# A change to a kernel

A Trainium2 kernel in raw Bass. Each change is traced through the code before it is run; then its result is given, and at the end why.

## The inputs

The reference program's inputs, by name, type and shape:

~~~text
x: float32 [3125, 16]
src: int32 [103125]
dst: int32 [103125]
edge_attr_13: float32 [103125, 13]
edge_type_8: int32 [103125]
L0_gnn_edge_emb: float32 [8, 256]
L0_gnn_w_ih: float32 [48, 16]
L0_gnn_w_hh: float32 [48, 16]
L0_gnn_b_ih: float32 [48]
L0_gnn_b_hh: float32 [48]
L1_gnn_fnet_w1: float32 [13, 32]
L1_gnn_fnet_b1: float32 [32]
L1_gnn_fnet_w2: float32 [32, 256]
L1_gnn_fnet_b2: float32 [256]
L1_gnn_gru_w_ih: float32 [48, 16]
L1_gnn_gru_w_hh: float32 [48, 16]
L1_gnn_gru_b_ih: float32 [48]
L1_gnn_gru_b_hh: float32 [48]
L2_gnn_W1: float32 [8, 16, 16]
L2_gnn_root1: float32 [16, 16]
L2_gnn_b1: float32 [16]
L2_gnn_W2: float32 [8, 16, 16]
L2_gnn_root2: float32 [16, 16]
L2_gnn_b2: float32 [16]
L3_gnn_W1: float32 [16, 64]
L3_gnn_b1: float32 [64]
L3_gnn_W2: float32 [64, 64]
L3_gnn_b2: float32 [64]
L3_gnn_W3: float32 [64, 16]
L3_gnn_b3: float32 [16]
~~~

## The kernel

This version passes the check below. Parts that the changes do not touch are left out, as marked.

~~~python
import concourse.bass as bass
from concourse import mybir
from contextlib import ExitStack
P = 128
N = 3125
E = 103125
F = 16
R = 8
A = 13
H1 = 32
H3 = 64
Q = 25
PN = N // Q
C = 24
NI = 17
J = 2 * NI * C
EP = P * J
ZROW = EP
G = 4
NG = C // G
MATVEC_GROUPS = 2
HI, LO = 98, 32
S = 9
PARTS = ((0, 9), (9, 8), (17, 8))
CX = 16
ROUND = 1.5 * 2 ** 23
KT = 102
T = 5
GRU = 4 * F
# ... lines 30 to 36 stand in the diff
    ACT = mybir.ActivationFunctionType
    X = mybir.AxisListType.X
    ctx = ExitStack()
    with ctx:
        def sb(name, shape, dt=f32):
            return ctx.enter_context(nc.sbuf_tensor(name, shape, dt))
        def sem(name):
            return ctx.enter_context(nc.semaphore(name))
        table16 = nc.dram_tensor("table16", (N, F), f32).ap()
        tableR = nc.dram_tensor("tableR", (N * R, F), f32).ap()
        table64 = nc.dram_tensor("table64", (N, H3), f32).ap()
        sums16 = nc.dram_tensor("sums16", (EP + 1, F), f32).ap()
        sums64 = nc.dram_tensor("sums64", (EP + 1, H3), f32).ap()
        counts = nc.dram_tensor("counts", (HI * LO,), f32).ap()
        keys = nc.dram_tensor("keys", (J, P), f16).ap()
# ... lines 52 to 56 left out
        typed = sb("typed", [P, J], i32)
        keeps = sb("keeps", [P, 2 * NI, F, 1 + C], bf16)
        norm = sb("norm", [P, J])
# ... lines 60 to 62 left out
        run2 = sb("run2", [P, 2, H3 * (1 + C)])
        flat2 = sb("flat2", [P, 2, C * H3])
# ... lines 65 to 74 left out
        hot_src = [hot_src2[:, h, :].bitcast(f8) for h in range(2)]
        pick = sb("pick", [P, CX, S])
        rmask = sb("rmask", [P, CX, R])
        attr2 = sb("attr2", [P, 2, C * P])
        hid = [attr2[0:3 * H1 + 1, h, 0:C * P // 2].bitcast(bf16) for h in range(2)]
# ... lines 80 to 86 stand in the diff
        ones = sb("ones", [P, P])
        hi_i = sb("hi_i", [P, HI], bf16)
        lo_i = sb("lo_i", [P, LO], bf16)
        pn_i = sb("pn_i", [P, PN])
        q_i = sb("q_i", [P, Q])
        part_i = sb("part_i", [P, 3])
        carry_p = sb("carry_p", [P, PN])
# ... lines 94 to 99 stand in the diff
        zero_b = sb("zero_b", [P, HI], bf16)
        dhi = sb("dhi", [P, J], bf16)
        dlo = sb("dlo", [P, J], bf16)
        def part(buf, n):
            return buf[:, :, :].rearrange("p a b -> p (a b)")[:, n * J:(n + 1) * J]
# ... lines 105 to 110 left out
        hot_hi = [hot[h][:, 0:C * HI].rearrange("p (c n) -> p c n", c=C) for h in range(2)]
        hot_lo = [hot[h][:, C * HI:C * (HI + LO)].rearrange("p (c n) -> p c n", c=C) for h in range(2)]
# ... lines 113 to 126 left out
        def by_slot(name, n, k=1):
            whole = sb(name, [P, k * Q * n])
# ... lines 129 to 146 stand in the diff
        wn23 = sb("wn23", [3 * H1 + 1, 3, F * F], bf16)
        wg1 = sb("wg1", [2 * F + 2, GRU])
        wr1 = sb("wr1", [F + 1, TAB + F])
        wr2 = sb("wr2", [F + 1, TAB + F])
        wc1 = sb("wc1", [F + 1, H3])
        wc2 = sb("wc2", [H3 + 1, H3])
        wc3 = sb("wc3", [H3, F])
# ... lines 154 to 165 stand in the diff
        keys_ps = ps[0:KT, 0:1024].rearrange("a (k e) -> a k e", e=P)
        def slots_ps(p, g):
# ... lines 168 to 174 stand in the diff
        s_const = sem("s_const")
# ... lines 176 to 182 stand in the diff
        s_endidx = sem("s_endidx")
        s_out_in, s_out = sem("s_out_in"), sem("s_out")
# ... lines 185 to 192 left out
        e_x3 = sem("e_x3")
        e_hot = [sem(f"e_hot{h}") for h in range(2)]
# ... lines 195 to 200 left out
        e_attr = [sem(f"e_attr{h}") for h in range(2)]
        e_hid_in = [sem(f"e_hid_in{h}") for h in range(2)]
        e_hid_ps = sem("e_hid_ps")
        e_hid = sem("e_hid")
# ... lines 205 to 209 left out
        k_b = [sem(f"k_b{h}") for h in range(2)]
        k_hot = sem("k_hot")
        k_stored = [sem(f"k_stored{h}") for h in range(2)]
        NB = 2 * NI
        class Pass:
            def __init__(self, table, index, sums, width, kind, gx, groups, before, typed_w=None):
                self.table, self.index, self.sums, self.width = table, index, sums, width
                self.kind, self.gx, self.ng, self.typed_w = kind, gx, groups, typed_w
# ... lines 218 to 238 stand in the diff
                     (tableR, typed, sums16, F, "norm", 3, 5, 2),
                     (table16, src, sums16, F, "plain", 4, 4, None),
                     (table64, src, sums64, H3, "plain", 4, 0, None),
                     (table16, src, sums16, F, "plain", 4, 4, None)):
            PASSES.append(Pass(*args[:7], PASSES[-1] if PASSES else None, args[7]))
        hist_in, hist_used = sem("hist_in"), sem("hist_used")
# ... lines 245 to 257 left out
        def steps(eng, count, body):
            body(0, True, False)
            with eng.Fori(1, count - 1) as t:
                body(t, False, False)
            body(count - 1, False, True)
# ... lines 263 to 266 left out
        def _(sp):
            sp.dma_start(x[:, :, :].rearrange("p q f -> p (q f)"),
                         x_in.rearrange("(p q) f -> p (q f)", q=Q)).then_inc(s_x, 16)
            sp.dma_start(wt[:, :], w_type).then_inc(s_x, 16)
            window = bass.AP(tensor=dst_in.tensor, offset=0, ap=[[J, P], [1, J + 2]])
# ... lines 272 to 290 stand in the diff
            def turn(first):
                if not first:
                    sp.sem_inc(s_turn["sp"], 1)
            def hot_load(p, b, h):
                sp.dma_start(hot_src2[:, h, 0:p.cx * 3 * P // 2],
                             hots[bass.ds(b, 1), :, (CX - p.cx) * 3 * P // 2:].rearrange("b p n -> p (b n)")).then_inc(e_hot[h], 16)
            def keys_load(b, h):
                at = keys.rearrange("j e -> (j e)")
                fro = at[bass.ds(b * (C * P) + (C - CX) * P, CX * P)].rearrange("(a n) -> a n", a=1)
                sp.dma_start(keys_b[h], fro.broadcast_to([P, CX * P])).then_inc(k_b[h], 16)
            def edge_pass(p):
                w = p.width
                sums = p.sums[0:EP, :].rearrange("(p j) f -> p (j f)", p=P)
# ... lines 304 to 321 stand in the diff
                        if p.kind == "matvec" and not final:
                            sp.wait_ge(e_w, t * (2 * NG) + (p.net_at + (h + 1) * NG))
# ... lines 324 to 337 stand in the diff
                                attr_load(t * 2 + (h + 2), h)
                            sp.wait_ge(e_hid3, t * 2 + (h + 1))
                            turn(first)
                            for k in range(4):
                                sp.dma_start(
                                    hiddens[bass.ds(t * 2 + h, 1), :, :, k, :].rearrange("b d i n -> (b i) d n"),
                                    hid3[h][k * H1:(k + 1) * H1, :, :]).then_inc(e_hid_stored[h], 16)
                        sp.wait_ge(e_flat, t * 2 + (p.blocks + h + 1))
                        sp.dma_start(sums[:, bass.ds((t * 2 + h) * (C * w), C * w)],
                                     flat[h][:, 0:C * w]).then_inc(e_stored[h], 16)
                steps(sp, NI, body)
                if p.number == 0:
                    for h in range(2):
                        sp.wait_ge(k_stored[h], 16 * NI)
                        sp.wait_ge(e_hid_stored[h], 64 * NI)
# ... lines 353 to 358 left out
            sp.dma_start(counts.rearrange("(a b) -> a b", b=LO), cnt[:, :]).then_inc(s_cnt, 16)
# ... lines 360 to 368 left out
            sp.wait_ge(s_zero, 32)
# ... lines 370 to 379 stand in the diff
                               pattern=[[1, P]], channel_multiplier=-1).then_inc(s_const, 1)
            pool.affine_select(out=above[:, :], in_=ones[:, :], compare_op=ALU.is_gt, fill=0.0, base=0,
                               pattern=[[-1, P]], channel_multiplier=1).then_inc(s_const, 1)
            pool.iota(hi_i[:, :], pattern=[[1, HI]], base=0, channel_multiplier=0,
                      allow_small_or_imprecise_dtypes=True).then_inc(s_const, 1)
            pool.iota(lo_i[:, :], pattern=[[1, LO]], base=0, channel_multiplier=0,
                      allow_small_or_imprecise_dtypes=True).then_inc(s_const, 1)
            pool.iota(pn_i[:, :], pattern=[[1, PN]], base=0, channel_multiplier=0,
                      allow_small_or_imprecise_dtypes=True).then_inc(s_const, 1)
            pool.iota(q_i[:, :], pattern=[[1, Q]], base=0, channel_multiplier=0,
                      allow_small_or_imprecise_dtypes=True).then_inc(s_const, 1)
            pool.iota(part_i[:, :], pattern=[[P, 3]], base=0, channel_multiplier=1,
                      allow_small_or_imprecise_dtypes=True).then_inc(s_const, 1)
            for p in PASSES:
                pool.wait_ge(s_tab, 16 * (p.number + 1))
                def body(t, first, final):
                    for h in range(2):
                        pool.wait_ge(e_slots, t * 2 + (p.blocks + h + 1))
                        if not first:
                            pool.sem_inc(s_turn["pool"], 1)
                        for c in range(p.cp):
                            pool.indirect_dma_start(
                                out=rows[h][:, c, 0:p.width], out_offset=None, in_=p.table[:, :],
                                in_offset=bass.IndirectOffsetOnAxis(ap=slot[h][:, c:c + 1], axis=0)
                            ).then_inc(e_got[h], 16)
# ... lines 405 to 408 left out
                for h in range(2):
                    pool.wait_ge(e_stored[h], 16 * (p.steps + NI))
# ... lines 411 to 416 left out
        def _(act):
# ... lines 418 to 422 left out
            def edge_pass(p):
                w = p.width
                def body(t, first, final):
                    for h in range(2):
                        if p.number == 0:
# ... lines 428 to 434 stand in the diff
                                n = p.type_at + h * p.ng + g
                                act.wait_ge(e_turned, t * (2 * p.ng) + (n + 1))
# ... lines 437 to 443 stand in the diff
                            act.wait_ge(e_stored[h], (t + p.steps) * 16)
                        nc.scalar.activation(
                            flat[h][:, 0:C * w].rearrange("p (j f) -> p f j", f=w),
                            run[h][:, 0:w, 1:1 + C], ACT.Copy).then_inc(e_flat, 1)
                steps(act, NI, body)
            def product(l):
                def body(g, first, final):
                    act.wait_ge(l_turned, g + (l.at + 1))
                    if not first:
                        act.wait_ge(l_made, g + l.at)
                    nc.scalar.activation(lt5[0:l.k, :, :], tr_ps[0:l.k, 0:T, 0:PN], ACT.Copy).then_inc(l_left, 1)
                steps(act, T, body)
            def root():
                activate(col[:, 1, :], col[:, 0, :], ACT.Sqrt)
            def gru(l):
# ... lines 459 to 469 stand in the diff
            root()
            edge_pass(PASSES[1])
            gru(L_gru[1])
            edge_pass(PASSES[2])
# ... lines 474 to 484 left out
            edge_pass(PASSES[6])
            product(L_gcn[1])
            product(L_gcn[2])
            edge_pass(PASSES[7])
# ... lines 489 to 495 stand in the diff
                    if not first:
                        pe.sem_inc(s_turn["pe"], 1)
                    for k in range(T):
                        i = nc.tensor.transpose(tr_ps[0:l.k, k, 0:PN], st5[:, k, 0:l.k], ident[0:PN, 0:PN])
                    i.then_inc(l_turned, 1)
                    pe.wait_ge(l_left, g + (l.at + 1))
                    if not first:
                        pe.sem_inc(s_turn["pe"], 1)
                        pe.wait_ge(l_copied, g + l.at)
                        pe.sem_inc(s_turn["pe"], 1)
                    for k in range(T):
                        i = nc.tensor.matmul(lin_ps[:, k, 0:l.n], lt5[0:l.k, k, :], l.w[:, :],
                                             start=True, stop=True)
                    i.then_inc(l_made, 1)
                steps(pe, T, body)
            def carries(p):
                pe.wait_ge(e_last, p.number + 1)
# ... lines 513 to 517 left out
                i.then_inc(e_carried, 1)
# ... lines 519 to 562 stand in the diff
                                                 start=(k == 0), stop=(k == 8), skip_group_check=True)
                            k += 1
# ... lines 565 to 570 stand in the diff
                    if h == 0:
                        picks(p, t, 1, g, first)
                    elif not final:
                        picks(p, t + 1, 0, g, first)
                def typed_part(t, h, g, first):
                    n = h * p.ng + g
                    pe.wait_ge(e_by_type, t * (2 * p.ng) + (p.type_at + n + 1))
                    turn(first)
                    if reused(t, p.type_at + n, 2):
                        pe.wait_ge(e_left, t * (2 * p.ng) + (p.type_at + n - 1))
# ... lines 581 to 587 stand in the diff
                    pe.wait_ge(e_left, t * (2 * p.ng) + (p.type_at + n + 1))
# ... lines 589 to 595 stand in the diff
                    n = p.net_at + h * NG + g
                    if g == 0:
                        pe.wait_ge(e_hid_in[h], (t + (p.attr_at + 1)) * 16)
                        turn(first)
# ... lines 600 to 602 left out
                    for c in range(G):
                        at = (g * G + c) * P
                        for d in range(3):
                            i = nc.tensor.matmul(edge_w[g % 2][:, c * F * F:(c + 1) * F * F], hid[h][:, at:at + P],
                                                 wn23[:, d, :], start=(d == 0), stop=(d == 2), skip_group_check=True)
# ... lines 608 to 613 stand in the diff
                                    next_picks(t, h, g // 2, first, final)
                                edge_matrices(t, h, g, first)
                        else:
                            for g in range(p.ng):
                                next_picks(t, h, g, first, final)
                                if p.is_typed:
                                    typed_part(t, h, g, first)
                                    if g:
                                        typed_product(t, h, g - 1, first)
# ... lines 623 to 628 stand in the diff
            for k in range(J // KT):
                i = nc.tensor.transpose(keys_ps[:, k, :], src_p[:, k * KT:(k + 1) * KT], ident[:, :])
            i.then_inc(k_out, 1)
            for n in range(2):
                pe.wait_ge(s_rows_in, n + 1)
                nc.tensor.matmul(misc_ps[:, 0:P], spread[:, :], ident[:, :], start=True,
                                 stop=True).then_inc(s_rows, 1)
            pe.wait_ge(s_rows_in, 3)
# ... lines 637 to 645 stand in the diff
            carries(PASSES[0])
            product(L_gru[0])
            for k in (1, 2):
                pick_pass(PASSES[k])
                carries(PASSES[k])
# ... lines 651 to 666 left out
        def _(dve):
# ... lines 668 to 684 left out
            def chained_steps(count, body):
                at = chain["n"]
# ... lines 687 to 701 left out
            def product(l, bias=True):
                def body(g, first, final):
                    if not first:
                        dve.wait_ge(l_turned, g + l.at)
                    V.tensor_scalar(st5[:, :, 0:l.k], state[:, bass.ds(g * T, T), 0:l.k], 1.0, None,
                                    ALU.mult).then_inc(l_staged, 1)
                    dve.wait_ge(l_made, g + (l.at + 1))
                    V.tensor_scalar(lin[:, bass.ds(g * T, T), 0:l.n], lin_ps[:, 0:T, 0:l.n], 1.0, None,
                                    ALU.mult).then_inc(l_copied, 1)
                steps(dve, T, body)
                dve.wait_ge(l_copied, l.at + T)
# ... lines 713 to 715 left out
            def masks(p, b):
                at = b * C + p.cp
# ... lines 718 to 726 left out
            def pick_mult(p, t, h, g, u):
                n = h * p.ng + g
                c0 = g * p.gx
                o = products(p, u)[:, 0:p.gx * S * F].rearrange("p (c q f) -> p c q f", c=p.gx, q=S)
                dve.wait_ge(e_picks, t * (2 * p.ng) + (p.pick_at + n + 1))
# ... lines 732 to 734 left out
            def pick_sum(p, t, h, g, u):
                n = h * p.ng + g
                c0 = p.cp + g * p.gx
                dve.wait_ge(e_picked, t * (2 * p.ng) + (p.pick_at + n + 1))
                sums_of[u] = mark(V.tensor_reduce(
                    rows[h][:, c0:c0 + p.gx, 0:F],
                    prods[u % 3][:, 0:p.gx * S * F].rearrange("p (c q f) -> p c f q", c=p.gx, q=S), X, ALU.add))
            def spread_types(p, t, h, g, u):
                n = h * p.ng + g
                c0 = g * p.gx
# ... lines 745 to 751 stand in the diff
            def pick_block(p, t, h):
                for g in range(p.ng):
# ... lines 754 to 759 left out
                if p.is_typed:
                    spread_types(p, t, h, p.ng - 2, p.ng - 2)
                    spread_types(p, t, h, p.ng - 1, p.ng - 1)
                    dve.wait_ge(e_by_type, t * (2 * p.ng) + (p.type_at + (h + 1) * p.ng))
# ... lines 764 to 775 left out
            def edge_pass(p, extra=None):
# ... lines 777 to 783 left out
                def body(t, first, final):
                    for h in range(2):
                        nt, nh = (t, 1) if h == 0 else (t + 1, 0)
                        more = p.ng and not (final and h == 1)
# ... lines 788 to 797 left out
                        if p.cp:
                            dve.wait_ge(e_got[h], t * (16 * p.cp) + (p.got_at + 16 * p.cp))
                        cols = C
# ... lines 801 to 811 stand in the diff
                        elif p.kind == "norm":
                            link(V.tensor_tensor(
                                m[:, 0:w, 1:1 + cols], rows[h][:, 0:cols, 0:w].rearrange("p j f -> p f j"),
                                norm[:, bass.ds((t * 2 + h) * C, cols)].unsqueeze(1).broadcast_to([P, w, cols]), ALU.mult))
# ... lines 816 to 847 left out
                V.tensor_tensor(msg2[:, 0, 0:Q * w].rearrange("p (q f) -> p q f", f=w),
                                run[1][:, 0:w, C].unsqueeze(1).broadcast_to([P, Q, w]),
                                carry_q[:, :].unsqueeze(2).broadcast_to([P, Q, w]), ALU.mult).then_inc(e_last, 1)
            def split(v):
                left = v
                for d in range(3):
                    link(V.tensor_copy(x3[:, d, :, :], left))
                    if d < 2:
                        link(V.tensor_tensor(x3r[:, :, :], left, x3[:, d, :, :], ALU.subtract))
                        left = x3r[:, :, :]
                dve.sem_inc(e_x3, 1)
# ... lines 859 to 863 left out
            def node_sums(p, o):
                w = p.width
                dve.wait_ge(e_ends, 16 * Q * (p.number + 1))
                dve.wait_ge(e_carried, p.number + 1)
# ... lines 868 to 871 left out
            def inverse_root():
                dve.sem_inc(s_act_in, 1)
# ... lines 874 to 888 left out
            def gru(l, h_in, h_out):
# ... lines 890 to 892 left out
                dve.sem_inc(s_act_in, 1)
# ... lines 894 to 901 left out
            dve.wait_ge(s_x, 32)
# ... lines 903 to 910 stand in the diff
            link(V.tensor_scalar(srcf, slot_of[:, :], float(PARTS[2][0]), None, ALU.is_ge))
            for behind, (q0, _), (q1, _) in ((src_t, *PARTS[0:2]), (srcf, *PARTS[1:3])):
                link(V.scalar_tensor_tensor(src_p, behind, float(P), src_p, ALU.mult, ALU.add))
                link(V.scalar_tensor_tensor(slot_of[:, :], behind, float(q0 - q1), slot_of[:, :], ALU.mult, ALU.add))
            dve.sem_inc(k_in, 1)
# ... lines 916 to 951 left out
            dve.sem_inc(s_rows_in, 1)
            dve.wait_ge(s_rows, 3)
            link(V.tensor_copy(carry2[:, :, :], misc_ps[:, 256:256 + 2 * R].rearrange("p (a r) -> p a r", a=2)))
            for r in range(R):
                link(V.tensor_scalar(fwd[:, :], mfirst[:, :], carry2[:, 0, r:r + 1], None, ALU.mult))
                link(V.scalar_tensor_tensor(fwd[:, :], mlast[:, :], carry2[:, 1, r:r + 1], fwd[:, :], ALU.mult, ALU.add))
                link(V.scalar_tensor_tensor(fwd[:, :], typ[:, :], float(r), fwd[:, :], ALU.is_equal, ALU.mult))
# ... lines 959 to 980 stand in the diff
                for d in range(3):
                    i = V.tensor_copy(hid3[h][:, d, :], relu)
                    if d < 2:
# ... lines 984 to 990 stand in the diff
            link(V.tensor_tensor_scan(cum[:, :], ones[0:PN, 0:Q], deg[:, :], 0.0, ALU.mult, ALU.add))
            dve.sem_inc(s_rows_in, 1)
# ... lines 993 to 1001 left out
            inverse_root()
# ... lines 1003 to 1009 stand in the diff
            link(V.tensor_tensor(wn2r[:, :], wn2r[:, :], wn23[:, 1, :], ALU.subtract))
            link(V.tensor_copy(wn23[:, 2, :], wn2r[:, :]))
            x_, y_, lin_ = x[:, :, :], y[:, :, :], lin[:, :, :]
# ... lines 1013 to 1017 left out
            dve.sem_inc(s_tab_in, 1)
            split(x_)
            for k, h_in in ((1, x_), (2, y_)):
# ... lines 1021 to 1024 left out
                if k == 1:
                    dve.sem_inc(s_tab_in, 1)
# ... lines 1027 to 1030 left out
            for k in range(2):
# ... lines 1032 to 1034 left out
                dve.sem_inc(s_tab_in, 1)
# ... lines 1036 to 1042 left out
            dve.sem_inc(s_act_in, 1)
            activated()
            link(V.tensor_reduce(col[:, 0, :], tmp2[:, :, 0:F], X, ALU.add))
            dve.sem_inc(s_act_in, 1)
# ... lines 1047 to 1051 left out
            dve.sem_inc(s_tab_in, 1)
# ... lines 1053 to 1060 left out
            dve.sem_inc(s_tab_in, 1)
# ... lines 1062 to 1069 left out
            dve.sem_inc(s_tab_in, 1)
# ... lines 1071 to 1077 left out
            dve.sem_inc(s_out_in, 1)
def kernel(**inputs):
# ... lines 1080 to 1100 left out
    def by_out(w):
        return w.reshape(-1, F, F).transpose(0, 2, 1).reshape(-1, F * F)
    attr = np.concatenate([a["edge_attr_13"], np.zeros((pad, A), np.float32)])
    arrays = {
        "x": a["x"],
# ... lines 1106 to 1112 stand in the diff
        "b_net1": np.concatenate([a["L1_gnn_fnet_b1"]] * 4).reshape(P, 1),
        "w_net2": by_out(np.concatenate([a["L1_gnn_fnet_w2"]] * 3 + [a["L1_gnn_fnet_b2"][None]])),
# ... lines 1115 to 1120 stand in the diff
        "w_gcn2": np.concatenate([a["L3_gnn_W2"], a["L3_gnn_b2"][None]]),
        "w_gcn3": a["L3_gnn_W3"],
        "b_gcn3": a["L3_gnn_b3"],
# ... lines 1124 to 1126 left out
    args = [nc.dram_tensor(k, v.shape, mybir.dt.from_np(v.dtype), kind="ExternalInput").ap() for k, v in arrays.items()]
# ... lines 1128 to 1130 left out
~~~

## The check

Each version is built for the chip and then run in the instruction-level simulator with its race detector on. The run must end, and the outputs must be finite and agree with the reference within bounds. A version can fail by a data race, a semaphore race, a deadlock, NaN or inf, wrong values, a read of memory that it has not written, or a refusal by the build. The simulator fills memory that was never written with NaN and refuses most reads of bytes that still belong to an earlier tile. The race detector takes semaphore waits and drains, with what follows from them, as order. Queue order serves between TensorE's matmuls and transposes, except in the row-tile case below; on another engine it does not order a compute instruction's write after an earlier compute instruction's read, whatever the distance. It also counts as data races, when nothing orders them, two engines on one PSUM bank and 32-partition quadrant, reads included; two matmuls from different row tiles of one tiling mode into one bank and quadrant; and two Pool instructions in which different Q7 cores both read or both write the same 16 partitions, the cores being counted from each operand's start partition. A wait on an engine's compute instruction covers its earlier compute instructions. Most reads of SBUF or PSUM bytes last written under another tensor's name are refused, padding included.

## Change 1, to the kernel above

~~~diff
--- before.py
+++ after.py
@@ -30,7 +30,7 @@
 TAB = R * F
 EPS = 1e-5
 def build(nc, x_in, src_in, dst_in, typ_in, attr_in, w_type, w_gru0, w_net1, b_net1, w_net2, w_gru1, w_rel1,
-          w_rel2, w_rel1s, w_rel2s, w_gcn1, w_gcn2, w_gcn3, b_gcn3, out):
+          w_rel2, w_type_s, w_rel1s, w_rel2s, w_gcn1, w_gcn2, w_gcn3, b_gcn3, out):
     f32, i32, bf16 = mybir.dt.float32, mybir.dt.int32, mybir.dt.bfloat16
     f16, f8 = mybir.dt.float16, mybir.dt.float8e4
     ALU = mybir.AluOpType
@@ -80,7 +80,7 @@
         prod = sb("prod", [P, G, F, F])
         prods = [prod[:, :, :, :].rearrange("p a b c -> p (a b c)")] + [
             msg2[:, h, F * (1 + C):F * (1 + C) + G * F * F] for h in range(2)]
-        relu = prod[:, 0:3, :, :].rearrange("p a b c -> p (a b c)")
+        relu = run2[:, 0, F * (1 + C):F * (1 + C) + C * P // 4]
         ident = sb("ident", [P, P])
         below = sb("below", [P, P])
         above = sb("above", [P, P])
@@ -94,6 +94,8 @@
         carry_q = sb("carry_q", [P, Q])
         by_type = attr2[:, 0, 0:CX * TAB].rearrange("p (c r f) -> p c r f", c=CX, r=R)
         by_type_t = [attr2[:, 1, 512 * k:512 * (k + 1)] for k in range(2)]
+        by_type0 = flat2[:, 0, C * F:C * F + 9 * TAB].rearrange("p (c r f) -> p c r f", c=9, r=R)
+        by_type0_t = [flat2[:, 1, C * F + 3 * P * k:C * F + 3 * P * (k + 1)] for k in range(2)]
         keys_b = [attr2[:, h, 2048:2048 + CX * P // 2].bitcast(f16) for h in range(2)]
         keys_t = sb("keys_t", [KT, J // KT, P], f16)
         spread = sb("spread", [P, P])
@@ -129,18 +131,18 @@
             return [whole[0:PN, i * Q * n:(i + 1) * Q * n].rearrange("p (q n) -> p q n", n=n) for i in range(k)], whole
         (ends,), ends_all = by_slot("ends", H3)
         (state,), state_all = by_slot("state", H3 + 1)
-        (lin,), lin_all = by_slot("lin", TAB + F)
+        (lin,), _ = by_slot("lin", TAB + F)
         (tmp, tmp2), tmp_all = by_slot("tmp", H3, 2)
-        attr = [whole[0:A, 0:C * P] for whole in (lin_all, tmp_all)]
+        attr = [tmp_all[0:4 * A, h * (C * P // 4):(h + 1) * (C * P // 4)] for h in range(2)]
         hid3 = [whole[:, 0:3 * C * P // 8].bitcast(bf16).rearrange("p (d n) -> p d n", d=3)
                 for whole in (ends_all, state_all)]
         col = sb("col", [PN, 3, Q])
         st5 = sb("st5", [PN, T, H3 + 1])
         lt5 = sb("lt5", [H3 + 1, T, PN])
         wt = sb("wt", [F, TAB])
-        ws = [None] + [sb(f"ws{k}", [TAB, F]) for k in (1, 2)]
+        ws = [sb(f"ws{k}", [TAB, F]) for k in range(3)]
         wg0 = sb("wg0", [2 * F + 2, GRU])
-        wn1 = sb("wn1", [A, H1])
+        wn1 = sb("wn1", [4 * A, P])
         bn1 = sb("bn1", [P, 1])
         wn2 = sb("wn2", [3 * H1 + 1, F * F])
         wn2r = sb("wn2r", [3 * H1 + 1, F * F])
@@ -154,12 +156,11 @@
         b3 = sb("b3", [PN, F])
         ps = ctx.enter_context(nc.psum_tensor("ps", [P, 8 * 512], f32))
         edge_w = [ps[:, 1024 * h:1024 * (h + 1)] for h in range(2)]
-        hid_ps = [ps[:, 1024 * h:1024 * (h + 1)].rearrange("p (a n) -> p a n", a=2)[:, :, 0:C * P // 8]
-                  for h in range(2)]
+        hid_ps = ps[:, 0:1024].rearrange("p (a n) -> p a n", a=2)[:, :, 0:C * P // 8]
         lin_ps = ps[0:PN, 0:1536].rearrange("p (t n) -> p t n", n=256)
         tr_ps = ps[:, 2048:3072].rearrange("p (t n) -> p t n", n=128)
         carry_ps = ps[0:PN, 0:4 * 512]
-        hist_ps = ps[0:HI, 3072:3072 + LO]
+        hist_ps = ps[0:HI, 3968:3968 + LO]
         misc_ps = ps[:, 3584:4096]
         turn_ps = [ps[:, 2048 + 512 * k:2560 + 512 * k] for k in range(2)]
         typed_ps = [ps[:, 3072 + 256 * k:3328 + 256 * k] for k in range(2)]
@@ -168,7 +169,10 @@
             if p.gx == 4:
                 at = 1024 * (g % p.buffers)
                 return ps[:, at:at + 1024].rearrange("p (c n) -> p c n", c=4)[:, :, 0:S * F]
-            bank = (0, 1, 2, 3, 7)[g % 5] if p.is_typed else 4 + g % 4
+            if p.number == 0:
+                bank = 2 + g % 2
+            else:
+                bank = (0, 1, 2, 3, 7)[g % 5] if p.is_typed else 4 + g % 4
             return ps[:, 512 * bank:512 * bank + 3 * S * F].rearrange("p (c n) -> p c n", c=3)
         s_edges, s_x, s_weights, s_attr_w, s_zero = (sem(n) for n in
             ("s_edges", "s_x", "s_weights", "s_attr_w", "s_zero"))
@@ -176,7 +180,7 @@
         s_dve = sem("s_dve")
         s_act = sem("s_act")
         s_act_in = sem("s_act_in")
-        s_turn = {n: sem(f"s_turn_{n}") for n in ("pool", "pe", "act", "sp")}
+        s_turn = {n: sem(f"s_turn_{n}") for n in ("pool", "pe", "act", "sp", "dve")}
         s_rows_in, s_rows = sem("s_rows_in"), sem("s_rows")
         s_hist, s_cnt_in, s_cnt, s_deg = sem("s_hist"), sem("s_cnt_in"), sem("s_cnt"), sem("s_deg")
         s_tab_in, s_tab = sem("s_tab_in"), sem("s_tab")
@@ -218,21 +222,22 @@
                 self.cx = gx * groups
                 self.cp = C - self.cx
                 self.is_typed = typed_w is not None and groups > 0
-                self.buffers = 5 if self.is_typed else 4
-                assert 2 * groups % self.buffers == 0
                 b = before
                 self.number = b.number + 1 if b else 0
+                self.buffers = 2 if self.number == 0 else 5 if self.is_typed else 4
+                assert 2 * groups % self.buffers == 0
+                self.by_type, self.by_type_t = (by_type, by_type_t) if self.number else (by_type0, by_type0_t)
                 self.blocks = self.number * NB
                 self.steps = self.number * NI
                 self.split_no = (b.split_no if b else 0) + (1 if groups else 0)
                 self.got_at = b.got_at + NI * b.cp * 16 if b else 0
-                self.hot_at = b.hot_at + (16 * NI if b.ng else 0) if b else 0
+                self.hot_at = b.hot_at + (16 * NI if b.ng and b.number else 0) if b else 0
                 self.pick_at = b.pick_at + NB * b.ng if b else 0
                 self.type_at = b.type_at + (NB * b.ng if b.is_typed else 0) if b else 0
                 self.net_at = b.net_at + (NB * NG if b.kind == "matvec" else 0) if b else 0
                 self.attr_at = b.attr_at + (NI if b.kind == "matvec" else 0) if b else 0
         PASSES = []
-        for args in ((tableR, typed, sums16, F, "plain", 4, 0, None),
+        for args in ((tableR, typed, sums16, F, "plain", 3, 3, 0),
                      (table16, src, sums16, F, "matvec", 3, MATVEC_GROUPS, None),
                      (table16, src, sums16, F, "matvec", 3, MATVEC_GROUPS, None),
                      (tableR, typed, sums16, F, "norm", 3, 5, 1),
@@ -272,19 +277,21 @@
             sp.dma_start(src[:, 0:J], src_in.rearrange("(p j) -> p j", p=P)).then_inc(s_edges, 16)
             sp.dma_start(typ[:, :], typ_in.rearrange("(p j) -> p j", p=P)).then_inc(s_edges, 16)
             sp.dma_start(dst[:, :], window).then_inc(s_edges, 16)
-            for to, fro in ((wg0, w_gru0), (wn1, w_net1), (bn1, b_net1), (wn2, w_net2), (wg1, w_gru1), (wr1, w_rel1),
-                            (wr2, w_rel2), (wc1, w_gcn1), (wc2, w_gcn2), (wc3, w_gcn3), (ws[1], w_rel1s), (ws[2], w_rel2s)):
+            for to, fro in ((wg0, w_gru0), (bn1, b_net1), (wn2, w_net2), (wg1, w_gru1), (wr1, w_rel1),
+                            (wr2, w_rel2), (wc1, w_gcn1), (wc2, w_gcn2), (wc3, w_gcn3), (ws[0], w_type_s), (ws[1], w_rel1s), (ws[2], w_rel2s)):
                 sp.dma_start(to[:, :], fro).then_inc(s_weights, 16)
             sp.dma_start(b3[:, :], b_gcn3.rearrange("(a f) -> a f", a=1).broadcast_to([PN, F])).then_inc(s_weights, 16)
-            sp.wait_ge(s_const, 1)
+            sp.wait_ge(s_const, 2)
+            for k in range(4):
+                sp.dma_start(wn1[k * A:(k + 1) * A, k * H1:(k + 1) * H1], w_net1).then_inc(s_weights, 16)
             sp.dma_start(sums16[EP:EP + 1, :], zero[0:1, 0:F]).then_inc(s_zero, 16)
             sp.dma_start(sums64[EP:EP + 1, :], zero[0:1, :]).then_inc(s_zero, 16)
             def store_table(n, to, fro):
                 sp.wait_ge(s_tab_in, n + 1)
                 sp.dma_start(to.rearrange("(p q a) f -> p q (a f)", p=PN, q=Q), fro).then_inc(s_tab, 16)
             def attr_load(b, h):
-                at = attr_in.rearrange("a j p -> a (j p)")
-                sp.dma_start(attr[h], at[:, bass.ds(b * (C * P), C * P)]).then_inc(e_attr[h], 16)
+                at = attr_in[bass.ds(b, 1), :, :].rearrange("b a n -> (b a) n")
+                sp.dma_start(attr[h], at).then_inc(e_attr[h], 16)
             def hid_load(b, h):
                 sp.dma_start(hid[h][0:3 * H1, :],
                              hiddens[bass.ds(b, 1), :, :, :, :].rearrange("b d i k n -> (b d i) (k n)")).then_inc(e_hid_in[h], 16)
@@ -304,18 +311,17 @@
                 if p.kind == "matvec":
                     hid_load(0, 0)
                     hid_load(1, 1)
-                if p.ng:
+                if p.ng and p.number:
                     hot_load(p, 0, 0)
                     hot_load(p, 1, 1)
                 if p.number == 0:
                     keys_load(0, 0)
-                    sp.wait_ge(s_tab, 16)
+                    keys_load(1, 1)
                     attr_load(0, 0)
                     attr_load(1, 1)
                 def body(t, first, final):
                     for h in range(2):
-                        more = not (final and h == 1)
-                        if p.ng and not final:
+                        if p.ng and p.number and not final:
                             sp.wait_ge(e_picks, t * (2 * p.ng) + (p.pick_at + (h + 1) * p.ng))
                             turn(first)
                             hot_load(p, t * 2 + (h + 2), h)
@@ -324,14 +330,13 @@
                             turn(first)
                             hid_load(t * 2 + (h + 2), h)
                         if p.number == 0:
-                            if more:
-                                if not (first and h == 0):
-                                    sp.wait_ge(k_hot, t * 2 + h)
-                                    turn(first)
-                                keys_load(t * 2 + (h + 1), 1 - h)
                             sp.wait_ge(k_hot, t * 2 + (h + 1))
                             sp.dma_start(hots[bass.ds(t * 2 + h, 1), :, :].rearrange("b p n -> p (b n)"),
                                          hot_src2[:, h, :]).then_inc(k_stored[h], 16)
+                            if not final:
+                                sp.wait_ge(k_hot, t * 2 + (h + 1))
+                                turn(first)
+                                keys_load(t * 2 + (h + 2), h)
                             if not final:
                                 sp.wait_ge(e_hid_ps, t * 2 + (h + 1))
                                 turn(first)
@@ -370,10 +375,11 @@
         @block.gpsimd
         def _(pool):
             pool.memset(zero[:, :], 0.0).then_inc(s_const, 1)
+            pool.memset(wn1[:, :], 0.0).then_inc(s_const, 1)
             pool.memset(ones[:, :], 1.0).then_inc(s_const, 1)
             pool.memset(ident[:, :], 0.0).then_inc(s_const, 1)
             pool.memset(zero_b[:, :], 0.0).then_inc(s_const, 1)
-            pool.wait_ge(s_const, 4)
+            pool.wait_ge(s_const, 5)
             pool.affine_select(out=ident[:, :], in_=ident[:, :], compare_op=ALU.not_equal, fill=1.0, base=0,
                                pattern=[[-1, P]], channel_multiplier=1).then_inc(s_const, 1)
             pool.affine_select(out=below[:, :], in_=ones[:, :], compare_op=ALU.is_gt, fill=0.0, base=0,
@@ -428,7 +434,7 @@
                             act.wait_ge(e_hid_ps, t * 2 + (h + 1))
                             if not (first and h == 0):
                                 act.wait_ge(e_hid3, t * 2 + h)
-                            nc.scalar.activation(relu.rearrange("p (a n) -> p a n", a=2), hid_ps[h], ACT.Relu,
+                            nc.scalar.activation(relu.rearrange("p (a n) -> p a n", a=2), hid_ps, ACT.Relu,
                                                  bias=bn1[:, 0:1]).then_inc(e_hid, 1)
                         if p.is_typed:
                             for g in range(p.ng):
@@ -437,7 +443,7 @@
                                 if reused(t, n, 2):
                                     act.wait_ge(e_typed, t * (2 * p.ng) + (n - 1))
                                 k = (h * p.ng + g) % 2
-                                nc.scalar.activation(by_type_t[k][:, 0:p.gx * P], turn_ps[k][:, 0:p.gx * P],
+                                nc.scalar.activation(p.by_type_t[k][:, 0:p.gx * P], turn_ps[k][:, 0:p.gx * P],
                                                      ACT.Copy).then_inc(e_left, 1)
                         act.wait_ge(e_scanned, t * 2 + (p.blocks + h + 1))
                         if not first:
@@ -459,11 +465,11 @@
                 product(l)
                 activate(tmp[:, :, 0:2 * F], lin[:, :, 0:2 * F], ACT.Sigmoid)
                 activate(y[:, :, :], tmp2[:, :, 0:F], ACT.Tanh)
-            act.wait_ge(s_const, 12)
+            act.wait_ge(s_const, 13)
             product(L_type)
             act.wait_ge(k_out, 1)
             nc.scalar.activation(keys_t[:, :, :], keys_ps, ACT.Copy).then_inc(k_left, 1)
-            act.wait_ge(s_weights, 208)
+            act.wait_ge(s_weights, 272)
             edge_pass(PASSES[0])
             root()
             gru(L_gru[0])
@@ -489,7 +495,7 @@
             root()
         @block.tensor
         def _(pe):
-            pe.wait_ge(s_const, 12)
+            pe.wait_ge(s_const, 13)
             def product(l):
                 def body(g, first, final):
                     pe.wait_ge(l_staged, g + (l.at + 1))
@@ -519,44 +525,38 @@
             def turn(first):
                 if not first:
                     pe.sem_inc(s_turn["pe"], 1)
-            def histogram_pass(p):
-                nc.tensor.matmul(hist_ps, zero_b[:, :], zero_b[:, 0:LO], start=True, stop=False)
-                def body(t, first, final):
-                    for h in range(2):
-                        pe.wait_ge(e_attr[h], t * 16 + 16)
-                        turn(first)
-                        if not first:
-                            pe.wait_ge(e_hid, t * 2 + (h - 1))
-                            turn(first)
-                        n = C * P // 8
-                        for k in range(4):
-                            for m in range(2):
-                                at = (2 * k + m) * n
-                                i = nc.tensor.matmul(hid_ps[h][k * H1:(k + 1) * H1, m, :], wn1[:, :],
-                                                     attr[h][:, at:at + n], start=True, stop=True)
-                        i.then_inc(e_hid_ps, 1)
-                        pe.wait_ge(hist_in, t * 2 + (h + 1))
-                        if not first:
-                            pe.sem_inc(s_turn["pe"], 1)
-                        for c in range(C):
-                            i = nc.tensor.matmul(hist_ps, hot_hi[h][:, c, :], hot_lo[h][:, c, :],
-                                                 start=False, stop=False)
-                        i.then_inc(hist_used, 1)
-                steps(pe, NI, body)
-                nc.tensor.matmul(hist_ps, zero_b[:, :], zero_b[:, 0:LO], start=False, stop=True).then_inc(s_hist, 1)
+            def first_products(t, h, first):
+                pe.wait_ge(e_attr[h], t * 16 + 16)
+                turn(first)
+                if not (first and h == 0):
+                    pe.wait_ge(e_hid, t * 2 + h)
+                    turn(first)
+                for m in range(2):
+                    i = nc.tensor.matmul(hid_ps[:, m, :], wn1[:, :],
+                                         attr[h][:, m * (C * P // 8):(m + 1) * (C * P // 8)], start=True, stop=True)
+                i.then_inc(e_hid_ps, 1)
+                pe.wait_ge(hist_in, t * 2 + (h + 1))
+                turn(first)
+                for c in range(C):
+                    i = nc.tensor.matmul(hist_ps, hot_hi[h][:, c, :], hot_lo[h][:, c, :], start=False, stop=False)
+                i.then_inc(hist_used, 1)
             def picks(p, t, h, g, first):
                 n = h * p.ng + g
                 if g == 0:
-                    pe.wait_ge(e_hot[h], t * 16 + (p.hot_at + 16))
+                    if p.number == 0:
+                        pe.wait_ge(k_hot, t * 2 + (h + 1))
+                    else:
+                        pe.wait_ge(e_hot[h], t * 16 + (p.hot_at + 16))
                     turn(first)
                 if reused(t, n, p.buffers):
                     pe.wait_ge(e_picked, t * (2 * p.ng) + (p.pick_at + n + 1 - p.buffers))
                     turn(first)
                 o = slots_ps(p, n)
+                skipped = 0 if p.number else CX - p.cx
                 for c in range(p.gx):
                     k = 0
                     for j, (q0, qn) in enumerate(PARTS):
-                        at = ((g * p.gx + c) * 3 + j) * P
+                        at = ((skipped + g * p.gx + c) * 3 + j) * P
                         for d in range(3):
                             i = nc.tensor.matmul(o[:, c, 0:qn * F], hot_src[h][0:PN, at:at + P],
                                                  x3[:, d, q0:q0 + qn, :].rearrange("p q f -> p (q f)"),
@@ -565,6 +565,8 @@
                 i.then_inc(e_picks, 1)
             def pick_pass(p):
                 pe.wait_ge(e_x3, p.split_no)
+                if p.number == 0:
+                    nc.tensor.matmul(hist_ps, zero_b[:, :], zero_b[:, 0:LO], start=True, stop=False)
                 for g in range(p.ng):
                     picks(p, 0, 0, g, True)
                 def next_picks(t, h, g, first, final):
@@ -581,7 +583,7 @@
                         turn(first)
                     for c in range(p.gx):
                         i = nc.tensor.transpose(turn_ps[n % 2][:, c * P:(c + 1) * P],
-                                                by_type[:, g * p.gx + c, :, :].rearrange("p r f -> p (r f)"), ident[:, :])
+                                                p.by_type[:, g * p.gx + c, :, :].rearrange("p r f -> p (r f)"), ident[:, :])
                     i.then_inc(e_turned, 1)
                 def typed_product(t, h, g, first):
                     n = h * p.ng + g
@@ -589,7 +591,7 @@
                     turn(first)
                     for c in range(p.gx):
                         k = (g * p.gx + c) * F
-                        i = nc.tensor.matmul(typed_ps[h][:, k:k + F], by_type_t[n % 2][:, c * P:(c + 1) * P],
+                        i = nc.tensor.matmul(typed_ps[h][:, k:k + F], p.by_type_t[n % 2][:, c * P:(c + 1) * P],
                                              ws[p.typed_w][:, :], start=True, stop=True)
                     i.then_inc(e_typed, 1)
                 def edge_matrices(t, h, g, first):
@@ -608,6 +610,8 @@
                     i.then_inc(e_w, 1)
                 def body(t, first, final):
                     for h in range(2):
+                        if p.number == 0:
+                            first_products(t, h, first)
                         if p.kind == "matvec":
                             for g in range(NG):
                                 if g % 2 == 0 and g // 2 < p.ng:
@@ -623,6 +627,8 @@
                             if p.is_typed:
                                 typed_product(t, h, p.ng - 1, first)
                 steps(pe, NI, body)
+                if p.number == 0:
+                    nc.tensor.matmul(hist_ps, zero_b[:, :], zero_b[:, 0:LO], start=False, stop=True).then_inc(s_hist, 1)
             pe.wait_ge(s_x, 32)
             product(L_type)
             pe.wait_ge(k_in, 1)
@@ -637,9 +643,9 @@
             nc.tensor.matmul(misc_ps[:, 256:256 + R], tfwd[:, :], edges2[:, 0, :], start=True, stop=True)
             nc.tensor.matmul(misc_ps[:, 256 + R:256 + 2 * R], tbwd[:, :], edges2[:, 1, :],
                              start=True, stop=True).then_inc(s_rows, 1)
-            pe.wait_ge(s_weights, 208)
+            pe.wait_ge(s_weights, 272)
             pe.wait_ge(k_left, 1)
-            histogram_pass(PASSES[0])
+            pick_pass(PASSES[0])
             pe.wait_ge(s_rows_in, 4)
             nc.tensor.matmul(misc_ps[0:PN, 0:1], below[0:PN, 0:PN], cum[:, Q - 1:Q], start=True,
                              stop=True).then_inc(s_rows, 1)
@@ -745,7 +751,7 @@
                 if reused(t, n, p.ng):
                     dve.wait_ge(e_turned, t * (2 * p.ng) + (p.type_at + n + 1 - p.ng))
                 after(sums_of[u])
-                V.tensor_tensor(by_type[:, c0:c0 + p.gx, :, :],
+                V.tensor_tensor(p.by_type[:, c0:c0 + p.gx, :, :],
                                 rows[h][:, p.cp + c0:p.cp + c0 + p.gx, 0:F].unsqueeze(2).broadcast_to([P, p.gx, R, F]),
                                 rmask[:, c0:c0 + p.gx, :].unsqueeze(3).broadcast_to([P, p.gx, R, F]),
                                 ALU.mult).then_inc(e_by_type, 1)
@@ -801,11 +807,14 @@
                         if p.is_typed:
                             cols = p.cp
                             dve.wait_ge(e_typed, t * (2 * p.ng) + (p.type_at + (h + 1) * p.ng))
-                            V.tensor_tensor(
-                                m[:, 0:F, 1 + p.cp:1 + C],
-                                typed_ps[h][:, 0:p.cx * F].rearrange("p (j f) -> p f j", f=F),
-                                norm[:, bass.ds((t * 2 + h) * C + p.cp, p.cx)].unsqueeze(1).broadcast_to([P, F, p.cx]),
-                                ALU.mult)
+                            messages = typed_ps[h][:, 0:p.cx * F].rearrange("p (j f) -> p f j", f=F)
+                            if p.kind == "plain":
+                                V.tensor_copy(m[:, 0:F, 1 + p.cp:1 + C], messages)
+                            else:
+                                V.tensor_tensor(
+                                    m[:, 0:F, 1 + p.cp:1 + C], messages,
+                                    norm[:, bass.ds((t * 2 + h) * C + p.cp, p.cx)].unsqueeze(1).broadcast_to([P, F, p.cx]),
+                                    ALU.mult)
                         if p.kind == "plain":
                             link(V.tensor_copy(m[:, 0:w, 1:1 + cols],
                                                rows[h][:, 0:cols, 0:w].rearrange("p j f -> p f j")))
@@ -903,8 +912,9 @@
             link(V.tensor_copy(state[:, :, 0:F], x[:, :, :]))
             product(L_type)
             dve.sem_inc(s_tab_in, 1)
+            split(x[:, :, :])
             dve.wait_ge(s_edges, 48)
-            dve.wait_ge(s_const, 12)
+            dve.wait_ge(s_const, 13)
             link(V.tensor_copy(srcf, src[:, :]))
             div_mod(srcf, src_p, slot_of[:, :])
             V.tensor_scalar(src_t, slot_of[:, :], float(PARTS[1][0]), None, ALU.is_ge)
@@ -959,22 +969,29 @@
                 link(V.tensor_tensor(norm[:, :], norm[:, :], fwd[:, :], ALU.add))
             link(V.tensor_scalar(norm[:, :], norm[:, :], 1.0, None, ALU.max))
             link(V.reciprocal(norm[:, :], norm[:, :]))
-            def hot_rows(t, h, first, final):
+            def hot_sources(t, h, first):
+                if not first:
+                    dve.wait_ge(k_stored[h], t * 16)
+                dve.wait_ge(k_b[h], t * 16 + 16)
+                dve.sem_inc(s_turn["dve"], 1)
+                for j in range(3):
+                    i = V.tensor_scalar(hot_src[h].rearrange("p (c j e) -> p c j e", c=CX, j=3)[:, :, j, :],
+                                        keys_b[h].rearrange("p (c e) -> p c e", e=P), part_i[:, j:j + 1], None,
+                                        ALU.is_equal, saturate=False)
+                i.then_inc(k_hot, 1)
+            def extra(t, h, first, final):
+                if h == 0:
+                    hot_sources(t, 1, first)
+                elif not final:
+                    hot_sources(t + 1, 0, False)
                 if not first:
                     dve.wait_ge(hist_used, t * 2 + (h - 1))
-                    dve.wait_ge(k_stored[h], t * 16)
-                dve.wait_ge(k_b[h], t * 16 + 16)
                 V.tensor_tensor(hot_hi[h][:, :, :],
                                 dhi[:, bass.ds((t * 2 + h) * C, C)].unsqueeze(2).broadcast_to([P, C, HI]),
                                 hi_i[:, :].unsqueeze(1).broadcast_to([P, C, HI]), ALU.is_equal)
                 V.tensor_tensor(hot_lo[h][:, :, :],
                                 dlo[:, bass.ds((t * 2 + h) * C, C)].unsqueeze(2).broadcast_to([P, C, LO]),
                                 lo_i[:, :].unsqueeze(1).broadcast_to([P, C, LO]), ALU.is_equal).then_inc(hist_in, 1)
-                for j in range(3):
-                    i = V.tensor_scalar(hot_src[h].rearrange("p (c j e) -> p c j e", c=CX, j=3)[:, :, j, :],
-                                        keys_b[h].rearrange("p (c e) -> p c e", e=P), part_i[:, j:j + 1], None,
-                                        ALU.is_equal, saturate=False)
-                i.then_inc(k_hot, 1)
                 if not first:
                     dve.wait_ge(e_hid_stored[h], t * 64)
                 dve.wait_ge(e_hid, t * 2 + (h + 1))
@@ -984,7 +1001,8 @@
                         link(i)
                         link(V.tensor_tensor(relu, relu, hid3[h][:, d, :], ALU.subtract))
                 i.then_inc(e_hid3, 1)
-            edge_pass(PASSES[0], extra=hot_rows)
+            hot_sources(0, 0, True)
+            edge_pass(PASSES[0], extra)
             dve.wait_ge(s_hist, 1)
             V.tensor_copy(cnt[:, :], hist_ps).then_inc(s_cnt_in, 1)
             dve.wait_ge(s_deg, 16)
@@ -1003,7 +1021,7 @@
             link(V.tensor_tensor(dinv[:, :], col[:, 1, :], have[:, :], ALU.mult))
             for h in range(2):
                 V.memset(hid[h][3 * H1:, :], 1.0)
-            dve.wait_ge(s_weights, 208)
+            dve.wait_ge(s_weights, 272)
             link(V.tensor_copy(wn23[:, 0, :], wn2[:, :]))
             link(V.tensor_tensor(wn2r[:, :], wn2[:, :], wn23[:, 0, :], ALU.subtract))
             link(V.tensor_copy(wn23[:, 1, :], wn2r[:, :]))
@@ -1106,7 +1124,7 @@
         "src": np.concatenate([a["src"], np.zeros(pad, np.int32)]),
         "dst": np.concatenate([np.full(1, -1, np.int32), a["dst"], np.full(pad, N, np.int32), np.full(1, N + 1, np.int32)]),
         "typ": np.concatenate([a["edge_type_8"], np.zeros(pad, np.int32)]),
-        "attr": attr.reshape(P, J, A).transpose(2, 1, 0),
+        "attr": attr.reshape(P, 2 * NI, 4, C // 4, A).transpose(1, 2, 4, 3, 0).reshape(2 * NI, 4 * A, C * P // 4),
         "w_type": a["L0_gnn_edge_emb"].reshape(R, F, F).transpose(2, 0, 1).reshape(F, TAB),
         "w_gru0": gru_weights(a["L0_gnn_w_ih"], a["L0_gnn_w_hh"], a["L0_gnn_b_ih"], a["L0_gnn_b_hh"]),
         "w_net1": a["L1_gnn_fnet_w1"],
@@ -1115,6 +1133,7 @@
         "w_gru1": gru_weights(a["L1_gnn_gru_w_ih"], a["L1_gnn_gru_w_hh"], a["L1_gnn_gru_b_ih"], a["L1_gnn_gru_b_hh"]),
         "w_rel1": rel_weights(a["L2_gnn_W1"], a["L2_gnn_root1"], a["L2_gnn_b1"]),
         "w_rel2": rel_weights(a["L2_gnn_W2"], a["L2_gnn_root2"], a["L2_gnn_b2"]),
+        "w_type_s": a["L0_gnn_edge_emb"].reshape(R, F, F).transpose(0, 2, 1).reshape(TAB, F),
         "w_rel1s": a["L2_gnn_W1"].reshape(TAB, F),
         "w_rel2s": a["L2_gnn_W2"].reshape(TAB, F),
         "w_gcn1": np.concatenate([a["L3_gnn_W1"], a["L3_gnn_b1"][None]]),
~~~

### Trace

1. The diff, hunk by hunk.
   - Signature: new input `w_type_s`.
   - `relu` moves from `prod` to `run2[:, 0, 400:1168]`.
   - `by_type0` (`flat2[:, 0, 384:1536]`) and `by_type0_t` (`flat2[:, 1, ...]`) are new.
   - `attr` becomes two [52, 768] halves of `tmp_all`, `ws[0]` exists, and `wn1` is [52, 128].
   - `hid_ps` is one buffer in banks 0-1. `hist_ps` moves from column 3072 (bank 6) to column 3968 (bank 7).
   - `slots_ps` uses banks 2 and 3 for pass 0. `s_turn["dve"]` is new.
   - `Pass`: pass 0 has gx 3, 3 groups, typed weight 0, 2 buffers. `hot_at` skips pass 0.
   - SP: weight loads, block-diagonal `wn1` loads, `keys_load` for both halves, and no `s_tab` wait before `attr_load`.
   - Pool: `wn1` memset; `s_const` thresholds 4 to 5 and 12 to 13; `s_weights` 208 to 272.
   - PE: `histogram_pass` becomes `first_products` inside `pick_pass(PASSES[0])`.
   - DVE: early `split(x)`, `hot_sources`, `extra`, plain typed messages.
   - Host: `attr` layout and `w_type_s`.

2. Do the start counts agree? The loop loads wg0, bn1, wn2, wg1, wr1, wr2, wc1, wc2, wc3, ws0, ws1, ws2, which is 12. With b3 and four `wn1` blocks there are 17 transfers, and 17*16 = 272. Pool has five memsets before `wait_ge(s_const, 5)`, then three selects and five iotas, giving 13. The counts match.

3. Are the `wn1` blocks written after the memset? SP waits `s_const` 2; the second increment is the `wn1` memset, and later ones come from Pool too. The wait on a Pool instruction covers its earlier ones. Each block `wn1[k*13:(k+1)*13, k*32:(k+1)*32]` fits [52, 128]. Ordered.

4. Do the new views fit? `flat2` rows hold 24*64 = 1536; `by_type0` ends at 384 + 9*128 = 1536. `by_type0_t` ends at 384 + 768 = 1152. The flat data of a 16-wide pass uses 0:384. `run2` rows hold 64*25 = 1600; `relu` spans 400:1168, above the 400 columns that a 16-wide run uses. `tmp_all` has 3200 columns and `attr` uses 1536. Everything fits, without overlap against the pass-0 use.

5. Could `attr_load` now land on `tmp` data still needed? Before pass 0 the printed DVE lines touch `state`, `st5` and `lin`, not `tmp`; the setup lines left out cannot be checked. No failure is shown here.

6. Is the matmul arithmetic right? `wn1` block k maps attribute rows 13k..13k+12 to outputs 32k..32k+31, and host `attr` puts quarter k of the block's 24 columns in those rows: reshape (P, 34, 4, 6, 13), transposed to (block, quarter, attribute, column, p). Two matmuls of 384 columns each fill banks 0 and 1. This is the old layout of `hid_ps`.

7. Does pass 0 picking line up? `cx` = 9, `cp` = 15, 2*3 % 2 == 0. Blocks n = 0, 1, 2 go to banks 2, 3, 2; the third waits `e_picked` for n - 1. Keys are loaded for the last 16 columns, from `C - CX` = 8. Pick columns are 15..23, which are hot-source columns 7..15.
   Pass 0 has `skipped = 0 if p.number else CX - p.cx`, and a conditional `A if cond else B` with number 0 gives B, so skipped = 16 - 9 = 7. For later passes it is 0, and `hot_load` already starts them at `CX - p.cx`. The indices agree.

8. Do the turns deadlock? `hot_sources(0, 0)` precedes the edge pass, so PE's first picks can meet `k_hot` 1. `extra(t, 0)` makes sources for (t, 1), and `extra(t, 1)` those for (t+1, 0). PE sends `e_hid_ps` before waiting `hist_in`, so DVE's `e_hid` wait can be met through ACT. Whether `extra` is called before `pick_block` stands in lines left out; the printed counts hold nothing circular. `keys_load(t*2 + h + 2)` waits `k_hot` t*2+h+1, the end of the read.

9. Which engines share bank 7 with the moved `hist_ps`? Columns 3584..4095 are bank 7, and `hist_ps` is partitions 0..97, columns 3968..3999, thus all four quadrants. `misc_ps` is all of bank 7. DVE does `dve.wait_ge(s_rows, 3)` and then `V.tensor_copy(carry2[:, :, :], misc_ps[:, 256:256 + 2 * R]...)`, a read of bank 7 in all four quadrants.

10. Does PE wait for that read before its first histogram write? After the `tfwd` and `tbwd` matmuls that raise `s_rows` to 3, PE executes `wait_ge(s_weights, 272)`, `wait_ge(k_left, 1)`, then `pick_pass(PASSES[0])`: `wait_ge(e_x3, p.split_no)` and at once `matmul(hist_ps, zero_b, zero_b[:, 0:LO], start=True, stop=False)`.
    - `s_weights` counts SP transfers and knows nothing of the copy.
    - `k_left` is ACT's copy of `keys_ps`, which depends on `k_out`, raised by PE before the `s_rows` matmuls.
    - `split_no` of pass 0 is 0 + 1 = 1. `split(x[:, :, :])` raises `e_x3` to 1 right after `product(L_type)`, long before the DVE line that copies `carry2`.
    - `pe.wait_ge(s_rows_in, 3)` stands before the matmuls, so it precedes the copy as well.
    No printed wait of PE follows the copy. The first wait that would come after it, `k_hot` or `hist_in`, is in `picks` or later, behind the zero matmul.

11. Is it a conflict although the columns differ (3840..3855 against 3968..3999)? The Trainium skill's PSUM page says that two engines in the same bank and quadrant collide even at disjoint columns, and that such accesses must be guarded by bank and quadrant. The detector counts it likewise. In the earlier version `hist_ps` lay in bank 6, away from this copy, so the exposure is new.

12. Remaining: do later bank-7 uses conflict? `cnt` is copied after `s_hist`, and PE's next `misc_ps` matmul waits `s_rows_in` 4, which DVE raises after it. No other `misc_ps` matmul runs inside the accumulation, so its bits survive. `turn_ps` (banks 4-5) and `typed_ps` (bank 6) are apart from `hist_ps`. Banks 0-1 are guarded by `k_left`, then by `e_hid`.

13. Weighing: shapes, counts and indexing close. One fault stands: PE's first zero matmul into bank 7 has no order against DVE's `carry2` copy from that bank. It is unordered on every schedule and is met before the first edge block. The forecast is a data race, a PSUM bank conflict.

Verdict before the run: it fails with a data race (chance of passing: 5 in 100).

### Result

The version failed with a data race.

~~~text
PsumBankConflict: PSUM bank conflict (core 0): DVE READ(ps) and the earlier PE WRITE(ps) both use PSUM bank 7, partitions 0-31, and nothing orders them: the earlier instruction is PE instruction #63 and engine DVE is only synchronized with PE instructions through #62.
Prior Instruction I-4412 :  PE Matmult wait:S[e_x3]>=1 out=[dt.float32@ps_set+3968:[[4096, 98], [1, 32]]] in=[dt.bfloat16@zero_b_set:[[98, 128], [1, 32]], dt.bfloat16@zero_b_set:[[98, 128], [1, 98]]] start_tensor_calc=True stop_tensor_calc=False tile_size=(128, 128) tile_position=(0, 0) 
Current Instruction I-12263 : DVE TensorCopy wait:S[s_rows]>=3 out=[dt.float32@carry2_set:[[16, 128], [1, 16]]] in=[dt.float32@ps_set+3840:[[4096, 128], [1, 16]]]  update:S[s_dve]++1
~~~

## Trying a fix

Step 10 found this fault. PE's zero matmul at `ps` column 3968, I-4412, waits only for `e_x3` 1; DVE's `carry2` read at 3840, I-12263, waits for `s_rows` 3, synchronized through PE #62, not #63. The matmul must follow `k_hot` 1, raised after that read.

~~~diff
--- before.py
+++ after.py
@@ -566,8 +566,8 @@
             def pick_pass(p):
                 pe.wait_ge(e_x3, p.split_no)
+                for g in range(p.ng):
+                    picks(p, 0, 0, g, True)
                 if p.number == 0:
                     nc.tensor.matmul(hist_ps, zero_b[:, :], zero_b[:, 0:LO], start=True, stop=False)
-                for g in range(p.ng):
-                    picks(p, 0, 0, g, True)
                 def next_picks(t, h, g, first, final):
                     if h == 0:
~~~

The first `picks` call waits for `k_hot` 1, raised by `hot_sources(0, 0, True)` after the `carry2` copy, so the moved matmul follows that read. It still precedes every histogram matmul, and the picks before it use banks 2 and 3, so no accumulation bits are lost. No count changes. The remaining risk is a second fault in the first pass, such as the place of `extra` in left-out lines or a semaphore race in the new waits. Chance of passing: 77 in 100.

The patched version passed the check.

The run confirms that the reported conflict is gone and that no other fault shows in the simulator; the patched version was not run on a chip. The patch cures the fault, though the zero matmul now also stands behind the third pick group's `e_picked` wait. "The matmul must follow `k_hot` 1" is too strict: DVE also raises `hist_in` 1 after the copy, and PE waits for it before the histogram matmuls.

## Why change 1 failed

What decides is bank and quadrant, not columns, as the PSUM page and the checker both have it. While `hist_ps` lay in bank 6, its opening matmul needed no wait on a reader of `misc_ps`.

On a chip (not run) the two are released at nearly the same point, and the PSUM page says an overlap raises `PSUM_COLLISION` and corrupts the read, so harm is possible.

The trace in hindsight. The forecast was right, by the reported cause. Steps 9 to 11 decided it, and they hold. Recounted: 17 transfers give 272, `s_const` is 13, `relu` ends at 1168, `by_type0` at 1536, `skipped` is 7, and pass 0 has `split_no` 1. Step 1 files the thresholds 12 to 13 and 208 to 272 under Pool, though they stand in the ACT, PE and DVE code; nothing rests on that.

Step 5 (`tmp` before pass 0) and step 8 (where `extra` is called) rested on left-out lines. The patched version differs only in where the zero matmul stands, so its pass settles both doubts for the simulator.

To carry over. When a PSUM accumulator is moved into another bank, list every engine that uses that bank and quadrant, whatever the columns. Then check that each of their accesses there, read or write, is ordered against the accumulator's. The opening zero matmul counts as the first write: it must come after a wait that covers the other engines' earlier accesses.
